# A change to a kernel

A Trainium2 kernel in raw Bass. Each change is traced through the code before it is run; then its result is given, and at the end why.

## The inputs

From the reference program:

~~~python
kernel_name = 'mk_seq_preln_d2_jaxref_r4_5b9f25'
~~~

The reference program's inputs, by name, type and shape:

~~~text
L0_attn_x: float32 [2, 2048, 256]
L0_attn_norm_w: float32 [256]
L0_attn_norm_b: float32 [256]
L0_attn_W_in: float32 [256, 1024]
L0_attn_conv_w: float32 [512, 1, 4]
L0_attn_conv_b: float32 [512]
L0_attn_W_x: float32 [512, 96]
L0_attn_W_dt: float32 [64, 512]
L0_attn_b_dt: float32 [512]
L0_attn_A_log: float32 [512, 16]
L0_attn_D: float32 [512]
L0_attn_W_out: float32 [512, 256]
L0_ffn_sim_matrix: float32 [256, 16]
L0_ffn_gates: float32 [16]
L0_ffn_q_proj: float32 [16, 256, 64]
L0_ffn_k_proj: float32 [16, 256, 64]
L0_ffn_v_proj: float32 [16, 256, 64]
L0_ffn_o_proj: float32 [16, 64, 256]
L1_attn_Wq: float32 [256, 256]
L1_attn_bq: float32 [256]
L1_attn_Wk: float32 [64, 256]
L1_attn_bk: float32 [64]
L1_attn_Wv: float32 [64, 256]
L1_attn_bv: float32 [64]
L1_attn_Wo: float32 [256, 256]
L1_attn_bo: float32 [256]
L1_ffn_q_proj_w: float32 [128, 256]
L1_ffn_router_w: float32 [48, 128]
L1_ffn_aux_keys: float32 [1024, 128]
L1_ffn_aux_values: float32 [1024, 256]
L1_ffn_reliability_mask: float32 [1024]
L1_ffn_unc_w1: float32 [64, 256]
L1_ffn_unc_b1: float32 [64]
L1_ffn_unc_w2: float32 [1, 64]
L1_ffn_unc_b2: float32 [1]
L1_ffn_gate_w1: float32 []
L1_ffn_gate_bias: float32 []
~~~

## The kernel

This version passes the check below. Parts that the changes do not touch are left out, as marked.

~~~python
import numpy as np
import concourse.bass as bass
from concourse import mybir
from contextlib import ExitStack
FP32 = mybir.dt.float32
BF16 = mybir.dt.bfloat16
ALU = mybir.AluOpType
ACT = mybir.ActivationFunctionType
AXIS_X = mybir.AxisListType.X
ds = bass.ds
B, L, D = 2, 2048, 256
T = B * L
TILE = 128
NT = T // TILE
CH = 512
TPC = CH // TILE
NCH = T // CH
CPB = L // CH
KD = D // 128
DI, DTR, NS, KC = 512, 64, 16, 4
NDI = DI // 128
EPS = 1e-5
class Chain:
    def __init__(self, eng, sem, base=0):
        self.eng, self.sem, self.base, self.n = eng, sem, base, 0
# ... lines 26 to 33 left out
class Scope(ExitStack):
# ... lines 35 to 37 left out
    def sb(self, name, shape, dt=FP32):
        return self.enter_context(self.nc.sbuf_tensor(f"{self.name}_{name}", shape, dt))
    def ps(self, name, shape, dt=FP32):
        return self.enter_context(self.nc.psum_tensor(f"{self.name}_{name}", shape, dt))
    def sem(self, name):
        self.sems.append(self.nc.alloc_semaphore(f"{self.name}_{name}"))
        return self.sems[-1]
# ... lines 45 to 65 left out
def at_least(eng, sem, value):
    if not isinstance(value, int) or value > 0:
        eng.wait_ge(sem, value)
def mamba_front(nc, a):
    with Scope(nc, "front") as s:
# ... lines 71 to 74 left out
        ident = s.sb("ident", [128, 128])
# ... lines 76 to 102 left out
        uT_view, gT_view, dT_view = (a[n].rearrange("(m p) t -> p m t", p=128) for n in ("uT", "gT", "dT"))
# ... lines 104 to 110 left out
        with nc.Block() as block:
            @block.sync
            def _(sp):
# ... lines 114 to 120 left out
                def store_u(c):
                    sp.wait_ge(u_ready, (c + 1) * NDI)
                    sp.dma_start(uT_view[:, :, ds(c * CH, CH)], uT[:]).then_inc(out_u, 16)
                    sp.wait_ge(g_ready, (c + 1) * NDI)
                    sp.dma_start(gT_view[:, :, ds(c * CH, CH)], gT[:]).then_inc(out_g, 16)
                    sp.wait_ge(dbl_ready, c + 1)
                    sp.dma_start(a["BC"][:, ds(c * CH, CH)], xdbl[DTR:DTR + 2 * NS, :]).then_inc(out_bc, 16)
                def store_d(c):
                    sp.wait_ge(d_ready, c + 1)
                    sp.dma_start(dT_view[:, :, ds(c * CH, CH)], dT[:]).then_inc(out_d, 16)
                load_x(0)
                for dst, src in ((ident[:], a["ident"]), (w_in[:], a["W_in"].rearrange("(k p) n -> p k n", p=128)),
# ... lines 133 to 139 left out
                    sp.dma_start(dst, src).then_inc(w_loaded, 16)
# ... lines 141 to 156 left out
            def _(pool):
                def first_root(c):
# ... lines 159 to 162 left out
                    nc.gpsimd.tensor_tensor(xr[:], x[:], xh[:], ALU.add).then_inc(xr_ready, 1)
# ... lines 164 to 166 left out
                def delta(c):
# ... lines 168 to 170 left out
                    nc.gpsimd.tensor_tensor(dT[:], sp_relu[:], sp_log[:], ALU.add).then_inc(d_ready, 1)
# ... lines 172 to 183 left out
            def _(dve):
                LN = CHUNK_LN_MARKS
                PER = 2 * LN + NDI * (KC - 1)
                def first_norm(c, base):
# ... lines 188 to 192 left out
                    dve.sem_inc(xh_ready, 1)
                    assert ch.n == LN
                def second_norm(c, base):
# ... lines 196 to 199 left out
                    dve.sem_inc(xn_ready, 1)
                def convolution(c, base):
                    ch = Chain(dve, dve_chain, base)
                    at_least(dve, u_ready, c * NDI)
                    for m0 in range(0, NDI, 2):
                        for k in range(KC):
                            for m in (m0, m0 + 1):
# ... lines 207 to 209 left out
                                else:
                                    dve.wait_ge(dve_chain, ch.base + (m0 // 2) * 2 * (KC - 1) + 2 * (k - 1) + (m - m0) + 1)
                                    ins = nc.vector.scalar_tensor_tensor(xc[:, m, :], xs[:, m, k:k + CH], conv_w[:, m, k:k + 1], xc[:, m, :], ALU.mult, ALU.add)
                                    if k < KC - 1:
                                        ch.mark(ins)
                                    else:
                                        ins.then_inc(conv_done, 1)
# ... lines 217 to 220 left out
                def body(c, start, last):
# ... lines 222 to 235 left out
                    for m in range(NDI):
# ... lines 237 to 239 left out
                        nc.vector.tensor_scalar(sp_relu[:, m, :], pXZ[:, m, :], b_dt[:, m:m + 1], 0.0, ALU.add, ALU.max).then_inc(dt_relu, 1)
                every_chunk(dve, body)
            @block.scalar
            def _(act):
                def move_in(c):
                    act.wait_ge(xnT_psum, c + 1)
                    at_least(act, z_proj, c * NDI)
                    for k in range(KD):
                        nc.scalar.activation(xnT[:, k, :], pT[:, k, :], ACT.Identity, bias=norm_b[:, k:k + 1], scale=norm_w[:, k:k + 1]).then_inc(xnT_ready, 1)
                def softplus(c):
                    lc = Chain(act, act_chain, c * 2 * NDI)
                    act.wait_ge(dt_read, (c + 1) * NDI)
                    for m in range(NDI):
                        lc.mark(nc.scalar.activation(sp_exp[:, m, :], sp_abs[:, m, :], ACT.Exp, scale=-1.0))
                    lc.wait()
                    at_least(act, d_ready, c)
# ... lines 256 to 258 left out
                    act.sem_inc(log_ready, 1)
                def silu_u(c, m):
                    act.wait_ge(conv_done, c * NDI + m + 1)
                    if m == 0:
                        at_least(act, out_u, c * 16)
                    nc.scalar.activation(uT[:, m, :], xc[:, m, :], ACT.Silu).then_inc(u_ready, 1)
                def silu_z(c, m):
                    act.wait_ge(z_proj, c * NDI + m + 1)
                    if m == 0:
                        at_least(act, out_g, c * 16)
# ... lines 269 to 271 left out
                def body(c, start, last):
# ... lines 273 to 285 left out
                    at_least(act, out_bc, c * 16)
                    nc.scalar.activation(xdbl[:], pDBL[0:DTR + 2 * NS, :], ACT.Identity).then_inc(dbl_ready, 1)
# ... lines 288 to 296 left out
            def _(pe):
                def transposes(c):
                    at_least(pe, xnT_ready, c * KD)
                    pe.wait_ge(xn_ready, c + 1)
                    for j in range(TPC):
                        for k in range(KD):
                            last = nc.tensor.transpose(pT[:, k, j * 128:(j + 1) * 128], xn[:, j, k * 128:(k + 1) * 128], ident[:])
# ... lines 304 to 306 left out
                def body(c, start, last):
                    pe.wait_ge(xnT_ready, (c + 1) * KD)
                    for m in range(NDI):
                        at_least(pe, dt_read, (c - 1) * NDI + m + 1)
                        for k in range(KD):
                            ins = nc.tensor.matmul(pXZ[:, m, :], w_in[:, k, m * 128:(m + 1) * 128], xnT[:, k, :], start=(k == 0), stop=(k == KD - 1))
                        ins.then_inc(x_proj, 1)
                    for m in range(NDI):
                        pe.wait_ge(x_evac, c * NDI + m + 1)
                        for k in range(KD):
                            ins = nc.tensor.matmul(pXZ[:, m, :], w_in[:, k, DI + m * 128:DI + (m + 1) * 128], xnT[:, k, :], start=(k == 0), stop=(k == KD - 1))
                        ins.then_inc(z_proj, 1)
                    at_least(pe, dbl_ready, c)
                    for m in range(NDI):
                        pe.wait_ge(u_ready, c * NDI + m + 1)
                        ins = nc.tensor.matmul(pDBL[0:DTR + 2 * NS, :], w_x[:, m, :], uT[:, m, :], start=(m == 0), stop=(m == NDI - 1))
                    ins.then_inc(dbl_psum, 1)
                    if not last:
                        transposes(c + 1)
                    pe.wait_ge(dbl_ready, c + 1)
                    for m in range(NDI):
                        pe.wait_ge(g_ready, c * NDI + m + 1)
                        nc.tensor.matmul(pXZ[:, m, :], w_dt[:, m * 128:(m + 1) * 128], xdbl[0:DTR, :], start=True, stop=True).then_inc(dt_psum, 1)
# ... lines 330 to 514 stand in the diff
def expert_front(nc, a):
    with Scope(nc, "moe") as s:
        w_out = s.sb("w_out", [128, NDI, D])
        w_qkv = s.sb("w_qkv", [128, KD, NE * QKV])
        sim, sim_sq = s.sb("sim", [128, KD, NE]), s.sb("sim_sq", [128, KD, NE])
        sim_inv, sim_eps = s.sb("sim_inv", [128, NE]), s.sb("sim_eps", [128, NE])
        gate_sig = s.sb("gate_sig", [128, NE])
        expert_no = s.sb("expert_no", [128, NE])
        ident, ones, mhalf = s.sb("ident", [128, 128]), s.sb("ones", [128, 128]), s.sb("mhalf", [128, NE])
        yT, xr = s.sb("yT", [128, NDI, CH]), s.sb("xr", [128, TPC, D])
        x1, xh, sq = s.sb("x1", [128, TPC, D]), s.sb("xh", [128, TPC, D]), s.sb("sq", [128, D])
        st, var, rstd = s.sb("st", [128, TPC, 8]), s.sb("var", [128, TPC]), s.sb("rstd", [128, TPC])
        ssq, ssq_clamped, inv_norm = s.sb("ssq", [128, TPC]), s.sb("ssq_clamped", [128, TPC]), s.sb("inv_norm", [128, TPC])
# ... lines 528 to 536 left out
        pP = s.ps("pP", [128, NP, CH])
        pT = s.ps("pT", [128, KD, CH])
        pX = s.ps("pX", [128, CH])
        pQK = s.ps("pQK", [128, CH])
# ... lines 541 to 548 left out
        yT_view = a["yT"].rearrange("(m p) t -> p m t", p=128)
        xr_view, x1_view, rw_view, v_view = (a[n].rearrange("(n p) d -> p n d", p=128) for n in ("xr", "x1", "rw", "v0"))
        PAIRS = NE // 2
        BANKS = TPC * PAIRS
        NW = 7
        with nc.Block() as block:
            @block.sync
            def _(sp):
                for dst, src in ((ident[:], a["ident"]), (w_out[:], a["W_out"].rearrange("(m p) n -> p m n", p=128)),
                                 (sim[:], a["sim"].rearrange("(k p) n -> p k n", p=128)),
                                 (gate_sig[:], a["gates"].broadcast_to([128, NE])),
                                 (expert_no[:], a["expert_no"]), (w_qkv[:, 0, :], a["w_qkv"][0:128, :]), (w_qkv[:, 1, :], a["w_qkv"][128:256, :])):
                    sp.dma_start(dst, src).then_inc(w_loaded, 16)
                sp.dma_start(yT[:], yT_view[:, :, 0:CH]).then_inc(y_in, 16)
                sp.dma_start(xr[:], xr_view[:, 0:TPC, :]).then_inc(y_in, 16)
                def stores(c, more):
                    sp.wait_ge(x1_ready, (c + 1) * TPC)
                    sp.dma_start(x1_view[:, ds(c * TPC, TPC), :], x1[:]).then_inc(x1_out, 16)
                    if more:
                        sp.dma_start(yT[:], yT_view[:, :, ds((c + 1) * CH, CH)]).then_inc(y_in, 16)
# ... lines 569 to 577 left out
                with sp.Fori(1, NCH - 1) as c:
                    sp.wait_ge(x1_ready, (c + 1) * TPC)
                    sp.dma_start(x1_view[:, ds(c * TPC, TPC), :], x1[:]).then_inc(x1_out, 16)
                    sp.dma_start(yT[:], yT_view[:, :, ds((c + 1) * CH, CH)]).then_inc(y_in, 16)
# ... lines 582 to 595 left out
            def _(pool):
# ... lines 597 to 611 left out
            def _(dve):
                def head(c, base):
# ... lines 614 to 616 left out
                    for j in range(TPC):
                        dve.wait_ge(x1_psum, c * TPC + j + 1)
                        nc.vector.tensor_tensor(x1[:, j, :], pX[:, (j % 2) * D:(j % 2 + 1) * D], xr[:, j, :], ALU.add).then_inc(x1_ready, 1)
# ... lines 620 to 624 left out
                    dve.sem_inc(xh_ready, 1)
# ... lines 626 to 630 left out
                def gate(c, base):
# ... lines 632 to 634 left out
                    for j in range(TPC):
                        nc.vector.scalar_tensor_tensor(logit[:, j, :], pX[:, j * NE:(j + 1) * NE], inv_norm[:, j:j + 1], gate_sig[:], ALU.mult, ALU.subtract).then_inc(lg_read, 1)
# ... lines 637 to 647 left out
                    nc.vector.tensor_tensor(shifted[:], gated[:], gmax[:, :].unsqueeze(2).broadcast_to([128, TPC, NE]), ALU.subtract).then_inc(shift_ready, 1)
# ... lines 649 to 662 left out
                    nc.vector.tensor_tensor(rw[:], expd[:], total[:, :].unsqueeze(2).broadcast_to([128, TPC, NE]), ALU.mult).then_inc(rw_ready, 1)
                    dve.wait_ge(rw_ready, c + 1)
                    assert ch.n == GATE, ch.n
                def mix(c, j, base):
                    ch = Chain(dve, dve_sem, base + j * 2 * PAIRS)
                    for e in range(NE):
                        bank = (j * PAIRS + e // 2) % NP
                        src = pP[:, bank, (e % 2) * QKV:(e % 2 + 1) * QKV]
                        dst = acc[:, j, e % 2, :]
                        if e % 2 == 0:
                            dve.wait_ge(p_psum, c * BANKS + j * PAIRS + e // 2 + 1)
                        if e < 2:
                            ins = nc.vector.tensor_scalar(dst, src, rw[:, j, e:e + 1], None, ALU.mult)
                        else:
                            dve.wait_ge(dve_sem, ch.base + e - 1)
                            ins = nc.vector.scalar_tensor_tensor(dst, src, rw[:, j, e:e + 1], dst, ALU.mult, ALU.add)
# ... lines 679 to 683 left out
                    nc.vector.tensor_tensor(mixed[:, j, :], acc[:, j, 0, :], acc[:, j, 1, :], ALU.add).then_inc(mix_ready, 1)
                dve.wait_ge(w_loaded, 16 * NW)
                nc.vector.tensor_tensor(sim_sq[:], sim[:], sim[:], ALU.mult).then_inc(simsq_ready, 1)
# ... lines 687 to 689 left out
                for k in range(KD):
                    ins = nc.vector.tensor_tensor(sim[:, k, :], sim[:, k, :], sim_inv[:], ALU.mult)
                    ins.then_inc(sim_ready, 1)
# ... lines 693 to 710 left out
            def _(act):
# ... lines 712 to 718 left out
                def move_in(c):
                    act.wait_ge(xT_psum, c + 1)
                    act.wait_ge(p_psum, c * BANKS)
                    for k in range(KD):
                        nc.scalar.activation(xT[:, k, :], pT[:, k, :], ACT.Copy).then_inc(xT_ready, 1)
                def gate(c):
                    act.wait_ge(shift_ready, c + 1)
                    act.wait_ge(rw_ready, c)
                    nc.scalar.activation(expd[:], shifted[:], ACT.Exp).then_inc(exp_ready, 1)
# ... lines 728 to 743 left out
            def _(pe):
# ... lines 745 to 815 left out
def causal_attention(nc, a):
# ... lines 817 to 819 left out
    KO = NE * HD // 128
    with Scope(nc, "causal") as s:
        ident, above = s.sb("ident", [128, 128]), s.sb("above", [128, 128])
# ... lines 823 to 852 left out
        with nc.Block() as block:
            @block.sync
            def _(sp):
# ... lines 856 to 889 left out
            def _(dve):
                with dve.Fori(0, B) as b:
                    def peak(qt):
                        dve.wait_ge(s_psum, b * QT + qt + 1)
                        diag = pS[:, qt * 128:(qt + 1) * 128]
# ... lines 895 to 912 left out
                    def add(qt):
                        dve.wait_ge(o_psum, b * QT + qt + 1)
                        if qt == 0:
                            dve.wait_ge(x_in, (b + 1) * 16)
                        nc.vector.tensor_tensor(x[:, qt, :], pO[:, 0:D], x[:, qt, :], ALU.add).then_inc(x_ready, 1)
# ... lines 918 to 935 left out
            def _(act):
# ... lines 937 to 954 left out
            def _(pe):
                with pe.Fori(0, B) as b:
# ... lines 957 to 971 left out
                    def mixed_transposes(t):
                        pe.wait_ge(mix_ready, b * QT + t + 1)
                        src = mixed[:, t % 2, :, :].rearrange("p e d -> p (e d)")
# ... lines 975 to 980 left out
                    def outputs(t, m0, m1):
                        for m in range(m0, m1):
# ... lines 983 to 986 left out
                            ins = nc.tensor.matmul(pO[:, 0:D], mixedT[:, m, :], w_o[:, m, :], start=(m == 0), stop=(m == KO - 1))
# ... lines 988 to 1027 left out
NH, NKV, HW = 16, 4, 16
KVD = NKV * HW
def rotary_front(nc, a):
    with Scope(nc, "rot") as s:
        NQ = D // 128
        ROWS = [128] * NQ + [KVD]
        NPC = len(ROWS)
        ident, mhalf = s.sb("ident", [128, 128]), s.sb("mhalf", [128, TPC])
# ... lines 1036 to 1042 left out
        straight, crossed, q, rest = (s.sb(n, [128, NPC, CH]) for n in ("straight", "crossed", "q", "rest"))
        part = [s.sb(f"part{i}", [128, NPC, CH], BF16) for i in range(3)]
# ... lines 1045 to 1055 left out
        W = D + KVD
# ... lines 1057 to 1064 left out
        with nc.Block() as block:
            @block.sync
            def _(sp):
# ... lines 1068 to 1088 left out
            def _(pool):
# ... lines 1090 to 1094 left out
                def add(c):
                    for m, r in enumerate(ROWS):
                        pool.wait_ge(crossed_ready, c * NPC + m + 1)
                        pool.wait_ge(rest_ready, c * NPC)
                        nc.gpsimd.tensor_tensor(q[0:r, m, :], straight[0:r, m, :], crossed[0:r, m, :], ALU.add).then_inc(q_ready, 1)
# ... lines 1100 to 1105 left out
            def _(dve):
# ... lines 1107 to 1140 left out
            def _(act):
# ... lines 1142 to 1190 left out
def full_attention(nc, a):
    G = NH // NKV
# ... lines 1193 to 1228 left out
    with Scope(nc, "attn") as s:
        ident, ident_bf = s.sb("ident", [128, 128]), s.sb("ident_bf", [128, 128], BF16)
# ... lines 1231 to 1235 left out
        peak, rest = s.sb("peak", [128, G, 4]), s.sb("rest", [128, G, 4])
# ... lines 1237 to 1246 left out
        const_in, ones_set, ctx_out = (s.sem(n) for n in ("const_in", "ones_set", "ctx_out"))
        kmax_clear, kexp_clear, q_clear, v_clear = (s.sem(n) for n in ("kmax_clear", "kexp_clear", "q_clear", "v_clear"))
        kmax_in, kexp_in, v_in = ([s.sem(f"{n}_{par}") for par in ("even", "odd")] for n in ("kmax_in", "kexp_in", "v_in"))
# ... lines 1250 to 1263 left out
        with nc.Block() as block:
            @block.sync
            def _(sp):
                def load_k(bg, par, tile, rows, k0, n, sem):
                    b, g = bg // NKV, bg % NKV
                    for row, part in rows:
                        src = a["k_parts"][part, ds(g * HW, HW), ds(b * L + k0, n)]
# ... lines 1271 to 1274 left out
                def load_q(bg, qc, rows):
                    b, g = bg // NKV, bg % NKV
                    for row, part in rows:
                        src = a["q_parts"][part, ds(g * G * HW, G * HW), ds(b * L + qc * CH, CH)].rearrange("(h r) t -> r h t", h=G)
# ... lines 1279 to 1315 left out
            def _(pool):
# ... lines 1317 to 1347 left out
            def _(act):
# ... lines 1349 to 1386 left out
            def _(dve):
# ... lines 1388 to 1421 left out
            def _(pe):
# ... lines 1423 to 1516 left out
def key_lookup(nc, a):
    KV = NK // 128
    GONE = -3.0e38
    with Scope(nc, "look") as s:
        ident, ones, mhalf = s.sb("ident", [128, 128]), s.sb("ones", [128, 128]), s.sb("mhalf", [128, TPC])
# ... lines 1522 to 1568 left out
        with nc.Block() as block:
            @block.sync
            def _(sp):
# ... lines 1572 to 1590 left out
            def _(pool):
# ... lines 1592 to 1604 left out
            def _(dve):
# ... lines 1606 to 1642 left out
                def finish(c, j):
                    n, b = c * TPC + j, j % 2
                    dve.wait_ge(weight_ready, n + 1)
                    nc.vector.reciprocal(winv[:, b:b + 1], wsum[:, b:b + 1]).then_inc(winv_ready, 1)
                    dve.wait_ge(winv_ready, n + 1)
                    dve.wait_ge(look_psum, n + 1)
                    nc.vector.tensor_scalar(look_all[:, ds(n, 1), :], pL[:, 0:D], winv[:, b:b + 1], None, ALU.mult).then_inc(look_ready, 1)
# ... lines 1650 to 1682 left out
                nc.vector.scalar_tensor_tensor(var_v[:], tmp_v[:], 0.25, var_v[:], ALU.mult, ALU.add).then_inc(var_all, 1)
# ... lines 1684 to 1691 left out
                dve.wait_ge(look_ready, NT)
                with dve.Fori(0, NCH // 2) as pair:
                    for par in range(2):
                        c = pair * 2 + par
                        dve.wait_ge(out_done[par], pair * 16)
                        for j in range(TPC):
                            n = c * TPC + j
                            nc.vector.scalar_tensor_tensor(result[:, par, j, :], look_all[:, ds(n, 1), :], gate[:, ds(n, 1)], sum_all[:, ds(n, 1), :], ALU.mult, ALU.add).then_inc(out_ready, 1)
            @block.scalar
            def _(act):
                def move(c, what, dst):
                    n = t_use(c, what)
                    act.wait_ge(t_psum, n + 1)
                    for k in range(2):
                        ins = nc.scalar.activation(dst(k), pT[:, k, :], ACT.Copy)
                    ins.then_inc(t_moved, 1)
                def head(c):
                    act.wait_ge(x_psum, c * XPER + 3)
                    nc.scalar.activation(query[:], pX[:], ACT.Copy).then_inc(query_ready, 1)
                def tail(c):
                    act.wait_ge(x_psum, c * XPER + 4)
                    nc.scalar.activation(rq[0:RD, :], pX[0:RD, :], ACT.Copy, scale=float(RD) ** -0.5).then_inc(rq_ready, 1)
                    act.wait_ge(x_psum, c * XPER + 5)
                    nc.scalar.activation(h1[:], pX[0:UH, :], ACT.Gelu, bias=b_u1[:, 0:1]).then_inc(h1_ready, 1)
                def expo(c, j):
# ... lines 1717 to 1719 left out
                    nc.scalar.activation(expd[:, b, :], pS[:, b, :], ACT.Exp, bias=ntop[:, b:b + 1]).then_inc(exp_ready, 1)
# ... lines 1721 to 1752 left out
                nc.scalar.activation(gate[:], gate[:], ACT.Sigmoid, bias=scalars[:, 2:3], scale=scalars[:, 1:2]).then_inc(gate_ready, 1)
            @block.tensor
            def _(pe):
# ... lines 1756 to 1849 left out
                    if more:
                        route(c + 1)
                    lookup(c, 3)
                    if more:
                        learn(c + 1)
                with pe.Fori(0, NCH - 1) as c:
                    body(c, True)
                body(NCH - 1, False)
                pe.wait_ge(lsum_ready, 1)
                nc.tensor.matmul(pX[:, 0:1], ones[:], tmp_v[:, 0:1], start=True, stop=True).then_inc(lsum_psum, 1)
        s.clear()
def build_program(nc, inputs, out):
# ... lines 1862 to 1868 stand in the diff
        a[name] = nc.dram_tensor(f"mid_{name}", shape, dt, kind="Internal").ap()
    for stage in (mamba_front, selective_scan, expert_front, causal_attention, rotary_front, full_attention, key_lookup):
        stage(nc, a)
def columns(v, parts=128):
    v = np.asarray(v)
    return np.ascontiguousarray(np.swapaxes(v.reshape((-1, parts) + v.shape[1:]), 0, 1))
def lay_out(i):
    g = {k.replace('L0_attn_', 'm_').replace('L0_ffn_', 'e_').replace('L1_attn_', 'h_').replace('L1_ffn_', 'f_'): np.ascontiguousarray(np.asarray(v)) for k, v in i.items()}
    a = {'x': g['m_x'].reshape(-1, 256), 'ident': np.eye(128, dtype=np.float32)}
    a['W_in'], a['W_x'], a['W_dt'], a['W_out'] = g['m_W_in'], g['m_W_x'], g['m_W_dt'], g['m_W_out']
# ... lines 1879 to 1885 stand in the diff
    a['expert_no'] = np.tile(np.arange(16, dtype=np.float32), (128, 1))
    qkv = np.concatenate([g['e_q_proj'], g['e_k_proj'], g['e_v_proj']], axis=2)
    a['w_qkv'] = np.ascontiguousarray(qkv.transpose(1, 0, 2).reshape(256, -1))
    a['w_o'] = g['e_o_proj'].reshape(1024, 256)
    a['above'] = np.triu(np.full((128, 128), -1e30, np.float32), 1)
    place = np.arange(16)
    partner = np.where(place < 8, 2 * place + 1, 2 * (place - 8))
    rows = lambda n: (np.arange(n) // 16) * 16 + partner[np.arange(n) % 16]
    w = [g['h_Wq'], g['h_Wk'], g['h_Wq'][rows(256)], g['h_Wk'][rows(64)]]
    a['w_qk'] = np.ascontiguousarray(np.concatenate(w, axis=0).T)
    a['w_v'] = np.ascontiguousarray(g['h_Wv'].T)
    a['b_v'] = g['h_bv'].reshape(1, 64)
    b_qk = np.zeros((128, 6), np.float32)
# ... lines 1899 to 1901 left out
    freq = (1.0 / np.float32(10000.0) ** (np.arange(0, 16, 2, dtype=np.float32) / np.float32(16))).astype(np.float32)
    turn = (np.arange(2048, dtype=np.float32)[None, :] * freq[np.arange(128) % 8][:, None]).astype(np.float32)
    a['cos'] = np.cos(turn).astype(np.float32)
    a['sin'] = np.sin(turn).astype(np.float32) * np.where(np.arange(128) % 16 < 8, -1, 1).astype(np.float32)[:, None]
    t = lambda v: np.ascontiguousarray(v.T)
# ... lines 1907 to 1913 left out
def kernel(**inputs):
# ... lines 1915 to 1918 left out
    tensors = {n: nc.dram_tensor(f"in_{n}", v.shape, mybir.dt.from_np(v.dtype), kind="ExternalInput").ap() for n, v in arrays.items()}
    out = nc.dram_tensor("out_0", (T, D), FP32, kind="ExternalOutput").ap()
    build_program(nc, tensors, out)
    r = run_bass_kernel_spmd(nc, [{f"in_{n}": v for n, v in arrays.items()}], core_ids=[0])
    return r.results[0]["out_0"].reshape(B, L, D)
~~~

## The check

Each version is built for the chip and then run in the instruction-level simulator with its race detector on. The run must end, and the outputs must be finite and agree with the reference within bounds. A version can fail by a data race, a semaphore race, a deadlock, NaN or inf, wrong values, a read of memory that it has not written, or a refusal by the build. The simulator fills memory that was never written with NaN and refuses most reads of bytes that still belong to an earlier tile.

## Change 1, to the kernel above

~~~diff
--- before.py
+++ after.py
@@ -330,185 +330,207 @@
                 every_chunk(pe, body)
         s.clear()
 def selective_scan(nc, a):
-    STEPS = NS * CPB
-    ROUNDS = B * NDI
-    SPLIT = 3
-    NSTATE = 3
-    NDBU = 4
-    AHEAD = NDBU - 1
+    MP = 2
+    UNITS = B * (NDI // MP) * CPB
+    G_UNIT = NS
+    K_UNIT = NS * MP
+    PAIRS = NS // 2
+    BQ = NS // 4
+    NDBU, NHC = 3, 3
+    LAST = UNITS * G_UNIT
+    D_AT = (6, 10)
+    FINAL_AT = 4
+    def place(u):
+        b, rest = divmod(u, (NDI // MP) * CPB)
+        mp, j = divmod(rest, CPB)
+        return b, mp, j
     with Scope(nc, "scan") as s:
-        b_all = s.sb("b_all", [128, NS, L])
-        delta, u = s.sb("delta", [128, 2, L]), s.sb("u", [128, 2, L])
-        g, du = s.sb("g", [128, L]), s.sb("du", [128, L])
-        a_log, decay = s.sb("a_log", [128, 2, NS + 1]), s.sb("decay", [128, 2, NS])
-        c_parts = s.sb("c_parts", [96, L], BF16)
-        pick = s.sb("pick", [96, NS, 128], BF16)
-        part_of = s.sb("part_of", [96, NS])
         ident = s.sb("ident", [128, 128])
-        dbu, h, hc = s.sb("dbu", [128, NDBU, CH]), s.sb("h", [128, NSTATE, CH]), s.sb("hc", [128, 2, CH])
-        y_acc = s.ps("y_acc", [128, CPB, CH])
-        abar, c_all = s.ps("abar", [128, 2, CH]), s.ps("c_all", [128, 2, CH])
-        c_raw, c_rest = h[:, 0, :], h[:, 1, :]
-        c_split = dbu[:, 0:2, :].rearrange("p a c -> p (a c)").bitcast(BF16)[:, 0:SPLIT * CH].rearrange("p (i c) -> p i c", i=SPLIT)
-        const_in, craw_in, split_done, split_out, cparts_in = (s.sem(n) for n in (
-            "const_in", "craw_in", "split_done", "split_out", "cparts_in"))
-        b_in = [s.sem(f"b_in{n}") for n in range(NS)]
-        du_in = [s.sem("du_in_even"), s.sem("du_in_odd")]
-        g_in, y_out = s.sem("g_in"), s.sem("y_out")
-        du_ready, dbu_ready, decay_exp, decay_ready = (s.sem(n) for n in (
-            "du_ready", "dbu_ready", "decay_exp", "decay_ready"))
-        abar_ready, scan_done, c_ready, c_used, hc_added, acc_read, y_half, y_ready, zeroed = (s.sem(n) for n in (
-            "abar_ready", "scan_done", "c_ready", "c_used", "hc_added", "acc_read", "y_half", "y_ready", "zeroed"))
-        pick_made = s.sem("pick_made")
+        a_log, decay, diag = s.sb("a_log", [128, NDI, NS + 1]), s.sb("decay", [128, NDI, NS]), s.sb("diag", [128, NDI, 128])
+        c_t = s.sb("c_t", [128, NT, NS])
+        b_all = s.sb("b_all", [128, 2, NS, CH])
+        delta, u_in, g, du = (s.sb(n, [128, 2, MP, CH]) for n in ("delta", "u_in", "g", "du"))
+        dbu = s.sb("dbu", [128, NDBU, 2, MP, CH])
+        h = s.sb("h", [128, NS, MP, CH])
+        hcT = s.sb("hcT", [128, NHC, TPC, MP * 128])
+        y_acc = s.ps("y_acc", [128, MP, CH])
+        hT = s.ps("hT", [128, 4, CH])
+        abar = s.ps("abar", [128, 2, CH])
+        c_rows = h[0:NS, NS - T // (MP * CH):NS, :, :].rearrange("p n m c -> p (n m c)")
+        const_in, crow_in = s.sem("const_in"), s.sem("crow_in")
+        unit_in, g_in, y_out = ([s.sem(f"{n}_{par}") for par in ("even", "odd")] for n in ("unit_in", "g_in", "y_out"))
+        b_in = [[s.sem(f"b_in_{par}{i}") for i in range(4)] for par in ("even", "odd")]
+        decay_exp, decay_ready, diag_ready, c_psum, c_ready = (s.sem(n) for n in ("decay_exp", "decay_ready", "diag_ready", "c_psum", "c_ready"))
+        du_ready, dbu_ready, abar_ready, scan_done, turned, hc_ready, sum_done, skip_done, y_ready = (s.sem(n) for n in (
+            "du_ready", "dbu_ready", "abar_ready", "scan_done", "turned", "hc_ready", "sum_done", "skip_done", "y_ready"))
         dT_view, uT_view, gT_view, yT_view = (a[n].rearrange("(m p) t -> p m t", p=128) for n in ("dT", "uT", "gT", "yT"))
         BC = a["BC"]
         with nc.Block() as block:
             @block.sync
             def _(sp):
-                sp.dma_start(c_raw, BC[NS:2 * NS, :].rearrange("n (c t) -> (n c) t", t=CH)).then_inc(craw_in, 16)
-                sp.dma_start(part_of[:], a["part_of"]).then_inc(const_in, 16)
+                def part(view, u):
+                    b, mp, j = place(u)
+                    return view[:, mp * MP:(mp + 1) * MP, b * L + j * CH:b * L + (j + 1) * CH]
+                def load_unit(u):
+                    sp.dma_start(delta[:, u % 2, :, :], part(dT_view, u)).then_inc(unit_in[u % 2], 16)
+                    sp.dma_start(u_in[:, u % 2, :, :], part(uT_view, u)).then_inc(unit_in[u % 2], 16)
+                def load_gate(u):
+                    sp.dma_start(g[:, u % 2, :, :], part(gT_view, u)).then_inc(g_in[u % 2], 16)
+                def load_b(u, i):
+                    b, mp, j = place(u)
+                    src = BC[i * BQ:(i + 1) * BQ, b * L + j * CH:b * L + (j + 1) * CH]
+                    sp.dma_start(b_all[:, u % 2, i * BQ:(i + 1) * BQ, :], src.unsqueeze(0).broadcast_to([128, BQ, CH])).then_inc(b_in[u % 2][i], 16)
+                sp.dma_start(a_log[:], a["a_log_d"]).then_inc(const_in, 16)
+                load_unit(0)
+                load_b(0, 0)
                 sp.dma_start(ident[:], a["ident"]).then_inc(const_in, 16)
-                sp.wait_ge(split_done, 5)
-                for i in range(SPLIT):
-                    sp.dma_start(a["c_split"][i].rearrange("n (c t) -> (n c) t", t=CH), c_split[:, i, :]).then_inc(split_out, 16)
-                def load_round(q):
-                    b, m = divmod(q, NDI)
-                    sp.dma_start(a_log[:, q % 2, :], a["a_log_d"][:, m, :]).then_inc(du_in[q % 2], 16)
-                    sp.dma_start(delta[:, q % 2, :], dT_view[:, m, b * L:(b + 1) * L]).then_inc(du_in[q % 2], 16)
-                    sp.dma_start(u[:, q % 2, :], uT_view[:, m, b * L:(b + 1) * L]).then_inc(du_in[q % 2], 16)
-                def load_gate(q):
-                    b, m = divmod(q, NDI)
-                    sp.dma_start(g[:], gT_view[:, m, b * L:(b + 1) * L]).then_inc(g_in, 16)
-                def load_b(n, b):
-                    sp.dma_start(b_all[:, n, :], BC[n:n + 1, b * L:(b + 1) * L].broadcast_to([128, L])).then_inc(b_in[n], 16)
-                def load_c(b):
-                    for i in range(SPLIT):
-                        sp.dma_start(c_parts[32 * i:32 * i + NS, :], a["c_split"][i, :, b * L:(b + 1) * L]).then_inc(cparts_in, 16)
-                load_round(0)
-                load_b(0, 0)
-                sp.wait_ge(split_out, 16 * SPLIT)
-                sp.wait_ge(zeroed, 1)
-                load_c(0)
-                for n in range(1, NS):
-                    load_b(n, 0)
+                sp.dma_start(c_rows, BC[NS:2 * NS, :]).then_inc(crow_in, 16)
+                for i in range(1, 4):
+                    load_b(0, i)
+                load_unit(1)
                 load_gate(0)
-                load_round(1)
-                for q in range(ROUNDS):
-                    if (q + 1) % NDI == 0 and q + 1 < ROUNDS:
-                        for n in range(NS):
-                            sp.wait_ge(dbu_ready, q * STEPS + (n + 1) * CPB)
-                            load_b(n, (q + 1) // NDI)
-                        sp.wait_ge(c_ready, (q + 1) * STEPS)
-                        load_c((q + 1) // NDI)
-                    sp.wait_ge(y_ready, (q + 1) * CPB)
-                    b, m = divmod(q, NDI)
-                    sp.dma_start(yT_view[:, m, b * L:(b + 1) * L], u[:, q % 2, :]).then_inc(y_out, 16)
-                    if q + 1 < ROUNDS:
-                        load_gate(q + 1)
-                    if q + 2 < ROUNDS:
-                        sp.wait_ge(y_out, 16 * (q + 1))
-                        load_round(q + 2)
-                sp.wait_ge(y_out, 16 * ROUNDS)
+                for i in range(4):
+                    load_b(1, i)
+                load_gate(1)
+                for u in range(UNITS):
+                    if u + 2 < UNITS:
+                        for i in range(4):
+                            sp.wait_ge(dbu_ready, u * PAIRS + 2 * (i + 1))
+                            load_b(u + 2, i)
+                        sp.wait_ge(abar_ready, (u + 1) * K_UNIT)
+                        sp.wait_ge(skip_done, (u + 1) * MP)
+                        load_unit(u + 2)
+                    sp.wait_ge(y_ready, (u + 1) * MP)
+                    sp.dma_start(part(yT_view, u), g[:, u % 2, :, :]).then_inc(y_out[u % 2], 16)
+                    if u + 2 < UNITS:
+                        sp.wait_ge(y_out[u % 2], (u // 2 + 1) * 16)
+                        load_gate(u + 2)
+                for par in range(2):
+                    sp.wait_ge(y_out[par], UNITS // 2 * 16)
             @block.gpsimd
             def _(pool):
-                nc.gpsimd.memset(c_parts[:], 0.0).then_inc(zeroed, 1)
-                with pool.Fori(0, ROUNDS // 2) as pair:
-                    for par in range(2):
-                        q = pair * 2 + par
-                        pool.wait_ge(du_in[par], (pair + 1) * 48)
-                        pool.wait_ge(dbu_ready, q * STEPS)
-                        nc.gpsimd.tensor_tensor(du[:], delta[:, par, :], u[:, par, :], ALU.mult).then_inc(du_ready, 1)
-                        pool.wait_ge(du_ready, q + 1)
-                        for n in range(NS):
-                            pool.wait_ge(b_in[n], (pair // (NDI // 2) + 1) * 16)
-                            for j in range(CPB):
-                                k = n * CPB + j
-                                pool.wait_ge(scan_done, q * STEPS + k)
-                                nc.gpsimd.tensor_tensor(dbu[:, k % NDBU, :], du[:, j * CH:(j + 1) * CH], b_all[:, n, j * CH:(j + 1) * CH], ALU.mult).then_inc(dbu_ready, 1)
+                def make_du(u):
+                    pool.wait_ge(unit_in[u % 2], (u // 2 + 1) * 32)
+                    at_least(pool, dbu_ready, (u - 1) * PAIRS)
+                    nc.gpsimd.tensor_tensor(du[:, u % 2, :, :], delta[:, u % 2, :, :], u_in[:, u % 2, :, :], ALU.mult).then_inc(du_ready, 1)
+                make_du(0)
+                for u in range(UNITS):
+                    for i in range(PAIRS):
+                        pool.wait_ge(du_ready, u + 1)
+                        pool.wait_ge(b_in[u % 2][i // 2], (u // 2 + 1) * 16)
+                        p = u * PAIRS + i
+                        at_least(pool, scan_done, (p - NDBU + 1) * 2 * MP)
+                        du_pair = du[:, u % 2, :, :].unsqueeze(1).broadcast_to([128, 2, MP, CH])
+                        b_pair = b_all[:, u % 2, 2 * i:2 * i + 2, :].unsqueeze(2).broadcast_to([128, 2, MP, CH])
+                        nc.gpsimd.tensor_tensor(dbu[:, p % NDBU, :, :, :], du_pair, b_pair, ALU.mult).then_inc(dbu_ready, 1)
+                        if i == PAIRS // 2 and u + 1 < UNITS:
+                            make_du(u + 1)
             @block.scalar
             def _(act):
-                with act.Fori(0, ROUNDS // 2) as pair:
-                    for par in range(2):
-                        q = pair * 2 + par
-                        act.wait_ge(du_in[par], (pair + 1) * 48)
-                        nc.scalar.activation(decay[:, par, :], a_log[:, par, 0:NS], ACT.Exp).then_inc(decay_exp, 1)
-                        act.wait_ge(decay_exp, q + 1)
-                        nc.scalar.activation(decay[:, par, :], decay[:, par, :], ACT.Copy, scale=-1.0).then_inc(decay_ready, 1)
-                        act.wait_ge(decay_ready, q + 1)
-                        for k in range(STEPS):
-                            n, j = divmod(k, CPB)
-                            act.wait_ge(scan_done, q * STEPS + k - 1 + AHEAD)
-                            nc.scalar.activation(abar[:, k % 2, :], delta[:, par, j * CH:(j + 1) * CH], ACT.Exp, scale=decay[:, par, n:n + 1]).then_inc(abar_ready, 1)
+                def evacuate(G, half):
+                    u, n = divmod(G, G_UNIT)
+                    b, mp, j = place(u)
+                    act.wait_ge(turned, (G + 1) * MP)
+                    if half == 0:
+                        at_least(act, sum_done, 2 * (G - NHC + 1))
+                    for i in range(2):
+                        tile = 2 * half + i
+                        nc.scalar.activation(hcT[:, G % NHC, tile, :], hT[:, 2 * (G % 2) + half, i * 256:(i + 1) * 256], ACT.Copy,
+                                             scale=c_t[:, b * (L // TILE) + j * TPC + tile, n:n + 1]).then_inc(hc_ready, 1)
+                act.wait_ge(const_in, 32)
+                nc.scalar.activation(decay[:], a_log[:, :, 0:NS], ACT.Exp).then_inc(decay_exp, 1)
+                act.wait_ge(decay_exp, 1)
+                nc.scalar.activation(decay[:], decay[:], ACT.Copy, scale=-1.0).then_inc(decay_ready, 1)
+                act.wait_ge(decay_ready, 1)
+                for k in range(LAST * MP):
+                    G, m = divmod(k, MP)
+                    u, n = divmod(G, G_UNIT)
+                    b, mp, j = place(u)
+                    if n == 0 and m == 0:
+                        act.wait_ge(unit_in[u % 2], (u // 2 + 1) * 32)
+                    at_least(act, scan_done, k - 1)
+                    nc.scalar.activation(abar[:, k % 2, :], delta[:, u % 2, m, :], ACT.Exp, scale=decay[:, mp * MP + m, n:n + 1]).then_inc(abar_ready, 1)
+                    if k == 1:
+                        for i in range(NDI):
+                            nc.scalar.activation(diag[:, i, :], ident[:], ACT.Copy, scale=a_log[:, i, NS:NS + 1]).then_inc(diag_ready, 1)
+                        act.wait_ge(c_psum, 1)
+                        nc.scalar.activation(c_t[:].rearrange("p t n -> p (t n)"), hT[:, 3, :], ACT.Copy).then_inc(c_ready, 1)
+                        act.wait_ge(c_ready, 1)
+                    if G >= 2:
+                        evacuate(G - 2, m)
+                for G in (LAST - 2, LAST - 1):
+                    for half in range(2):
+                        evacuate(G, half)
             @block.vector
             def _(dve):
-                dve.wait_ge(craw_in, 16)
-                for i in range(SPLIT):
-                    nc.vector.tensor_copy(c_split[:, i, :], c_raw if i % 2 == 0 else c_rest).then_inc(split_done, 1)
-                    dve.wait_ge(split_done, 2 * i + 1)
-                    if i < SPLIT - 1:
-                        rest, new = (c_raw, c_rest) if i % 2 == 0 else (c_rest, c_raw)
-                        nc.vector.tensor_tensor(new, rest, c_split[:, i, :], ALU.subtract).then_inc(split_done, 1)
-                        dve.wait_ge(split_done, 2 * i + 2)
-                dve.wait_ge(const_in, 32)
-                nc.vector.tensor_copy(pick[:], part_of[:].unsqueeze(2).broadcast_to([96, NS, 128])).then_inc(pick_made, 1)
-                dve.wait_ge(split_out, 16 * SPLIT)
-                dve.sem_inc(scan_done, AHEAD)
-                with dve.Fori(0, ROUNDS // 2) as pair:
-                    for par in range(2):
-                        q = pair * 2 + par
-                        s0 = q * STEPS
-                        for k in range(STEPS + 1):
-                            n, j = divmod(k, CPB)
-                            if k < STEPS:
-                                dve.wait_ge(abar_ready, s0 + k + 1)
-                                dve.wait_ge(dbu_ready, s0 + k + 1)
-                                if j:
-                                    dve.wait_ge(scan_done, s0 + k + AHEAD)
-                                if k >= NSTATE:
-                                    dve.wait_ge(c_used, s0 + k - NSTATE + 1)
-                                state = h[:, (k - 1) % NSTATE, CH - 1:CH] if j else 0.0
-                                ins = nc.vector.tensor_tensor_scan(h[:, k % NSTATE, :], abar[:, k % 2, :], dbu[:, k % NDBU, :], state, ALU.mult, ALU.add)
-                                ins.then_inc(scan_done, 1)
-                            if k >= 1:
-                                dve.wait_ge(scan_done, s0 + k + AHEAD)
-                                dve.wait_ge(c_ready, s0 + k)
-                                dve.wait_ge(hc_added, s0 + k)
-                                nc.vector.tensor_tensor(hc[:, (k - 1) % 2, :], h[:, (k - 1) % NSTATE, :], c_all[:, (k - 1) % 2, :], ALU.mult).then_inc(c_used, 1)
-                        dve.wait_ge(hc_added, s0 + STEPS + 2)
-                        dve.wait_ge(g_in, (q + 1) * 16)
-                        dve.wait_ge(du_in[par], (pair + 1) * 48)
-                        dve.wait_ge(dbu_ready, s0 + STEPS)
-                        for j in range(CPB):
-                            t = slice(j * CH, (j + 1) * CH)
-                            nc.vector.scalar_tensor_tensor(u[:, par, t], u[:, par, t], a_log[:, par, NS:NS + 1], y_acc[:, j, :], ALU.mult, ALU.add).then_inc(acc_read, 1)
-                        for j in range(CPB):
-                            t = slice(j * CH, (j + 1) * CH)
-                            dve.wait_ge(acc_read, q * CPB + j + 1)
-                            nc.vector.tensor_tensor(u[:, par, t], u[:, par, t], g[:, t], ALU.mult).then_inc(y_ready, 1)
+                def finish(u):
+                    dve.wait_ge(sum_done, 2 * (u + 1) * G_UNIT)
+                    dve.wait_ge(g_in[u % 2], (u // 2 + 1) * 16)
+                    for m in range(MP):
+                        nc.vector.tensor_tensor(g[:, u % 2, m, :], y_acc[:, m, :], g[:, u % 2, m, :], ALU.mult).then_inc(y_ready, 1)
+                for k in range(LAST * MP):
+                    G, m = divmod(k, MP)
+                    u, n = divmod(G, G_UNIT)
+                    if k == (NS - T // (MP * CH)) * MP:
+                        dve.wait_ge(c_psum, 1)
+                    dve.wait_ge(abar_ready, k + 1)
+                    if k % 4 == 0:
+                        dve.wait_ge(dbu_ready, k // 4 + 1)
+                    at_least(dve, turned, k - K_UNIT + 1)
+                    if place(u)[2]:
+                        dve.wait_ge(scan_done, k - K_UNIT + 1)
+                    state = h[:, n, m, CH - 1:CH] if place(u)[2] else 0.0
+                    nc.vector.tensor_tensor_scan(h[:, n, m, :], abar[:, k % 2, :], dbu[:, (k // 4) % NDBU, n % 2, m, :], state, ALU.mult, ALU.add).then_inc(scan_done, 1)
+                    if u and k % K_UNIT == FINAL_AT - 1:
+                        finish(u - 1)
+                finish(UNITS - 1)
             @block.tensor
             def _(pe):
+                def turn(k):
+                    G, m = divmod(k, MP)
+                    pe.wait_ge(scan_done, k + 1)
+                    for half in range(2):
+                        if m == 0:
+                            at_least(pe, hc_ready, 4 * (G - 2) + 2 * (half + 1))
+                        for i in range(2):
+                            t = (2 * half + i) * 128
+                            last = nc.tensor.transpose(hT[:, 2 * (G % 2) + half, i * 256 + m * 128:i * 256 + (m + 1) * 128], h[:, G % G_UNIT, m, t:t + 128], ident[:])
+                    last.then_inc(turned, 1)
+                def add(G, half):
+                    u, n = divmod(G, G_UNIT)
+                    pe.wait_ge(hc_ready, 4 * G + 2 * (half + 1))
+                    if n == 0 and half == 0:
+                        at_least(pe, y_ready, u * MP)
+                    for i in range(2):
+                        tile = 2 * half + i
+                        for m in range(MP):
+                            last = nc.tensor.matmul(y_acc[:, m, tile * 128:(tile + 1) * 128], hcT[:, G % NHC, tile, m * 128:(m + 1) * 128], ident[:],
+                                                    start=(n == 0 and tile == 0), stop=(n == NS - 1 and tile == TPC - 1), is_transpose=True, skip_group_check=True)
+                    last.then_inc(sum_done, 1)
+                def skip(u, m):
+                    pe.wait_ge(unit_in[u % 2], (u // 2 + 1) * 32)
+                    pe.wait_ge(diag_ready, NDI)
+                    nc.tensor.matmul(y_acc[:, m, :], diag[:, place(u)[1] * MP + m, :], u_in[:, u % 2, m, :], start=False, stop=False, skip_group_check=True).then_inc(skip_done, 1)
                 pe.wait_ge(const_in, 32)
-                pe.wait_ge(pick_made, 1)
-                pe.sem_inc(hc_added, 2)
-                with pe.Fori(0, ROUNDS // 2) as pair:
-                    for par in range(2):
-                        q = pair * 2 + par
-                        s0 = q * STEPS
-                        pe.wait_ge(cparts_in, (pair // (NDI // 2) + 1) * 16 * SPLIT)
-                        for k in range(STEPS + 1):
-                            n, j = divmod(k, CPB)
-                            if k < STEPS:
-                                if k >= 2:
-                                    pe.wait_ge(c_used, s0 + k - 1)
-                                else:
-                                    pe.wait_ge(c_used, s0)
-                                nc.tensor.matmul(c_all[:, k % 2, :], pick[:, n, :], c_parts[:, j * CH:(j + 1) * CH], start=True, stop=True).then_inc(c_ready, 1)
-                            if k >= 1:
-                                n1, j1 = divmod(k - 1, CPB)
-                                pe.wait_ge(c_used, s0 + k)
-                                if k - 1 < CPB:
-                                    pe.wait_ge(acc_read, q * CPB)
-                                nc.tensor.matmul(y_acc[:, j1, :], ident[:], hc[:, (k - 1) % 2, :], start=(n1 == 0), stop=(n1 == NS - 1)).then_inc(hc_added, 1)
+                pe.wait_ge(crow_in, 16)
+                for t in range(NT):
+                    last = nc.tensor.transpose(hT[:, 3, t * NS:(t + 1) * NS], c_rows[:, t * 128:(t + 1) * 128], ident[0:NS, 0:NS])
+                last.then_inc(c_psum, 1)
+                for k in range(LAST * MP):
+                    G, m = divmod(k, MP)
+                    u, n = divmod(G, G_UNIT)
+                    if k == MP:
+                        pe.wait_ge(c_ready, 1)
+                    turn(k)
+                    if m == 0 and G >= 2:
+                        add(G - 2, 1)
+                    if m == 1 and G >= 1:
+                        add(G - 1, 0)
+                    if m == 1 and n in D_AT:
+                        skip(u, D_AT.index(n))
+                add(LAST - 2, 1)
+                add(LAST - 1, 0)
+                add(LAST - 1, 1)
         s.clear()
 NE, HD = 16, 64
 QKV = 3 * HD
@@ -1862,7 +1884,7 @@
     a = dict(inputs)
     a["out"] = out
     for name, shape, dt in (("xr", (T, D), FP32), ("uT", (DI, T), FP32), ("gT", (DI, T), FP32), ("dT", (DI, T), FP32),
-                            ("BC", (2 * NS, T), FP32), ("c_split", (3, NS, T), BF16), ("yT", (DI, T), FP32),
+                            ("BC", (2 * NS, T), FP32), ("yT", (DI, T), FP32),
                             ("x1", (T, D), FP32), ("rw", (T, NE), FP32), ("qkT", (2 * HD, T), FP32), ("v0", (T, HD), FP32),
                             ("x2", (T, D), FP32), ("q_parts", (3, D, T), BF16), ("k_parts", (3, KVD, T), BF16), ("v1", (T, KVD), FP32),
                             ("ctx", (T, D), FP32)):
@@ -1879,7 +1901,6 @@
     for n in ('norm_w', 'norm_b', 'conv_b', 'b_dt', 'A_log', 'D'):
         a[n] = columns(g['m_' + n])
     a['conv_w'] = columns(g['m_conv_w'].reshape(512, 4))
-    a['part_of'] = np.tile(np.eye(32, 16, dtype=np.float32), (3, 1))
     a['a_log_d'] = np.ascontiguousarray(np.concatenate([columns(g['m_A_log']), columns(g['m_D'])[:, :, None]], axis=2))
     a['sim'] = g['e_sim_matrix']
     a['gates'] = g['e_gates'].reshape(1, 16)
~~~

### Trace

1. Hunks in the diff's order.
   - Constants: NDI=4 and CPB=4 give UNITS = 2·2·4 = 16, G_UNIT=16, K_UNIT=32, PAIRS=8, LAST=256 and 512 scans.
   - Tensors: new `c_t`, `diag`, `hcT`; `h` keeps every state; `c_rows` aliases `h`. PSUM: `y_acc`, `hT`, `abar`.
   - Semaphores: parity pairs for unit, gate and store; eight `b_in`; the rest single.
   - SP: loads per unit. Pool: `du` and paired `dbu`. ACT: `abar`, `diag`, `c_t`, evacuations. DVE: scans and `finish`. PE: turns, transposing adds, skip term.
   - `build_program` loses `c_split`; `lay_out` loses `part_of`.

2. Space, in bytes per partition: ident 512, a_log 272, decay 256, diag 2048, c_t 2048, b_all 65536, four unit buffers 32768, dbu 24576, h 65536, hcT 12288. The sum is 205840 against about 212992, leaving 7152. PSUM is 2+4+2 = 8 banks, exactly full. Both fit.

3. Does the alias `c_rows` collide with scans? It is `h[0:16, 12:16]`, 4·2·512 = 4096 columns, and `BC[NS:2*NS, :]` is [16, 4096]. The first scan into slot 12 is k=24, where DVE has `dve.wait_ge(c_psum, 1)`, raised by the last of PE's 32 transposes, after `crow_in` 16. Their outputs fill `hT` bank 3, 32·16 = 512 columns. ACT copies that to `c_t` at k=1. PE waits `c_ready` at k=2, before G=1 writes banks 2 and 3, while turns 0 and 1 touch banks 0 and 1. Ordered.

4. Does Pool overwrite a live slot? For `dbu[:, p % 3]`, `(p - NDBU + 1) * 2 * MP` is 4 at p=3: scans 0 to 3, pair 0, are done. At p=127 it is 500, pair 124. `make_du(u+1)` runs at i=4 and waits `dbu_ready` u·8, so unit u-1's readers are finished. Operands are [128,2,2,512] with zero steps in the inputs: three free dims at most, all SBUF, legal for Pool.

5. DMA reuse. `load_b(u+2, i)` waits `dbu_ready` u·8+2(i+1), the last pair of that quarter. `load_unit(u+2)` also waits `abar_ready` 32(u+1) and `skip_done` 2(u+1); Pool's read of delta and u precedes its `dbu_ready`. Can two units' increments mix in `unit_in`? All three waiters (Pool, ACT, PE) have passed before the next pair of loads is issued, so 32 means both loads. `load_gate(u+2)` follows `y_out`, which follows `y_ready`, hence `finish` has passed `g_in`. Final wait is 128 per parity, eight stores of 16. No ambiguous wait.

6. `abar` and `h`. ACT waits `scan_done` k-1 before writing bank k%2, so scan k-2 has ended. DVE waits `turned` k-31 before overwriting `h[:, n, m]`, so turn k-32 has read it. The state comes from `h[:, n, m, CH-1:CH]`, which the same instruction later overwrites. Is that old value intact? `scan_done` k-31 covers its writer, and the initial value is taken before the stream reaches column 511. Chunks j are consecutive within (b, mp), and j=0 uses 0.0. The recurrence holds.

7. `hT` banks. `turn` for m=0 waits `hc_ready` 4(G-2)+2(half+1); at G=2 this is 2, then 4, matching `evacuate(0,0)` and `(0,1)`. m=1 follows on the same engine. ACT reads only after `turned` 2(G+1), both m, so PE and ACT never share a bank. `hcT` slot G%3 is reused after `sum_done` 2(G-2), i.e. after `add(G-3, 1)`. At the tail ACT evacuates 254 and 255, and PE adds (254,1), (255,0), (255,1), reaching 512.

8. Mathematics. `hT` holds [t, (m d)]; `scale=c_t[:, b*16+j*4+tile, n]` multiplies by C at time t on the partition. The add computes `hcT.T @ ident` back to [d, t]. The skip uses `diag` from column NS, which is D, times `u_in`, with index mp·2+m. Then g multiplies. This matches the removed formula.

9. Accumulation in `y_acc`. `start=(n == 0 and tile == 0)` clears bank m's bits for each m; tiles 1 to 3 then overwrite and set bits, later n add. By the Trainium skill's PSUM page, a 1- or 2-byte transpose never accumulates; these are fp32, and the same page says an fp32 transpose sets the bits. That the fp32 form adds is implied by its wording for the narrow ones. Skip runs at n=6 and n=10, when n up to 4 is fully added, so all bits are set and it adds everywhere. Group interleaving carries `skip_group_check=True`. A simulator that ignored accumulation under `is_transpose` would give wrong sums; nothing printed says so.

10. Is there a cycle at a unit edge, u=1? DVE scans k=35, then waits `sum_done` 32, from `add(15,1)`. PE issues that at k=34 after `turn(34)`, which needs scan 34 and `hc_ready` 60, `evacuate(15,1)`. ACT does this at k=35 after `abar(35)`, which needs `scan_done` 34; it needs `turned` 32. None needs `finish`. PE then does `turn(35)` and `add(16,0)`, which waits `evacuate(16,0)` (ACT k=36, needing `scan_done` 35) and `y_ready` 2 from the now-free `finish`. In the middle, G=100: `add(99,0)` at k=201 needs `abar(202)`, hence scan 200, already issued. At the start ACT's `c_psum` wait depends only on loads. No cycle closes.

11. Does `finish` race the next unit on `y_acc`? The first new write waits `y_ready` u·2; the previous unit's last add precedes `sum_done`. One PSUM operand on DVE is legal. `decay`, `diag` and `c_t` each have waits (`decay_ready`, `diag_ready` 4, ACT's own `c_ready`). Removed names `c_split` and `part_of` have no other printed reader.

12. Weighing: every slot, bank and count closes. The riskiest new access is the accumulating fp32 transpose into `y_acc`, carried by the start flag on tile 0 of n=0 and the written bits; next is `c_rows` inside `h`, closed by the `c_psum` wait at k=24. The forecast is a pass, with wrong values as the remaining doubt.

Verdict before the run: it passes the check (chance of passing: 80 in 100).

### Result

The version passed the check. It also gave the right result on a Trainium2 chip.

## Why change 1 passed

A near version failed with a data race:

~~~text
PsumBankConflict: PSUM bank conflict (core 0): DVE READ(scan_y_acc) and the earlier PE WRITE(scan_y_acc) both use PSUM bank 0, partitions 0-31, and nothing orders them: the earlier instruction is PE instruction #557 and engine DVE is only synchronized with PE instructions through #530.
Prior Instruction I-7644 :  PE Matmult out=[dt.float32@scan_y_acc_set+384:[[1024, 128], [1, 128]]] in=[dt.float32@scan_ident_set:[[128, 128], [1, 128]], dt.float32@scan_hcT_set+768:[[3072, 128], [1, 128]]] start_tensor_calc=False stop_tensor_calc=True is_transpose=True tile_size=(128, 128) tile_position=(0, 0) 
[cut]
~~~

From that version to this one:

~~~diff
--- before.py
+++ after.py
@@ -362,6 +362,6 @@
         b_in = [[s.sem(f"b_in_{par}{i}") for i in range(4)] for par in ("even", "odd")]
         decay_exp, decay_ready, diag_ready, c_psum, c_ready = (s.sem(n) for n in ("decay_exp", "decay_ready", "diag_ready", "c_psum", "c_ready"))
-        du_ready, dbu_ready, abar_ready, scan_done, turned, hc_ready, sum_done, skip_done, y_done, y_ready = (s.sem(n) for n in (
-            "du_ready", "dbu_ready", "abar_ready", "scan_done", "turned", "hc_ready", "sum_done", "skip_done", "y_done", "y_ready"))
+        du_ready, dbu_ready, abar_ready, scan_done, turned, hc_ready, sum_done, skip_done, y_ready = (s.sem(n) for n in (
+            "du_ready", "dbu_ready", "abar_ready", "scan_done", "turned", "hc_ready", "sum_done", "skip_done", "y_ready"))
         dT_view, uT_view, gT_view, yT_view = (a[n].rearrange("(m p) t -> p m t", p=128) for n in ("dT", "uT", "gT", "yT"))
         BC = a["BC"]
@@ -465,5 +465,5 @@
             def _(dve):
                 def finish(u):
-                    dve.wait_ge(y_done, u + 1)
+                    dve.wait_ge(sum_done, 2 * (u + 1) * G_UNIT)
                     dve.wait_ge(g_in[u % 2], (u // 2 + 1) * 16)
                     for m in range(MP):
@@ -508,6 +508,4 @@
                                                     start=(n == 0 and tile == 0), stop=(n == NS - 1 and tile == TPC - 1), is_transpose=True, skip_group_check=True)
                     last.then_inc(sum_done, 1)
-                    if n == NS - 1 and half == 1:
-                        pe.sem_inc(y_done, 1)
                 def skip(u, m):
                     pe.wait_ge(unit_in[u % 2], (u // 2 + 1) * 32)
~~~

The place where it could most easily have broken is the hand-over of `y_acc` from PE to DVE at the end of each unit. `finish` reads both banks of `y_acc`, so it must follow the completion of the unit's last transposing matmul.

The line that keeps it right is `dve.wait_ge(sum_done, 2 * (u + 1) * G_UNIT)`. `sum_done` rises by `last.then_inc(sum_done, 1)`, attached to the last matmul of each `add`: two per group, 32 per unit, so unit 0 needs 32 and unit 15 needs 512. The Trainium skill's PSUM page says that an increment attached to an engine instruction fires on completion, and that matmuls complete in program order, so the earlier matmuls are covered too.

The near version waited on `y_done`, raised by a separate `pe.sem_inc(y_done, 1)` after that matmul. The same page says a sequencer instruction waits only for earlier instructions to be dispatched. The message agrees: DVE is synchronized with PE only through #530, while the write #557 into `scan_y_acc` is unordered. Its output at offset 384 with `stop_tensor_calc=True` is `add` with n=15, tile 3, m=0.

In the other direction, `at_least(pe, y_ready, u * MP)` holds the next unit's first write until `finish` has read both banks.

The trace in hindsight. The forecast was right. Steps 10 and 11 decided it: step 10 ties DVE's wait for `sum_done` 32 to `add(15,1)`, and step 11 closes the return with `y_ready`. Neither says that the increment sits on the matmul itself, which is what the near version lacked.

Step 5 is right in "Pool's read of delta and u precedes its `dbu_ready`" but leaves out the reason: `pool.wait_ge(du_ready, u + 1)` stands before each `dbu` product, so the read has completed.

Step 10 miscounts in "`hc_ready` 60": `turn(34)` has G=17 and waits for 62 and then 64, and `add(15, 1)` waits for 64, the count that `evacuate(15,1)` reaches. The order that the step draws is unaffected.

Step 9 left fp32 transpose accumulation as a guess; the passing run, and the correct chip result, settle that the sums come out right here. Step 12's remaining doubt of wrong values is settled likewise.

To carry over. Where a change hands a PSUM accumulator from PE to DVE, check that the awaited increment is attached to the last matmul that writes it, to a later matmul or to a drain, and not to a separate `sem_inc` after it with no PE wait or drain between, and that the count covers the whole unit.
